# Edge-list loading in setup regrouped under one helper, with the edge weights loaded during the attention stage

A Trainium2 kernel in raw Bass, reviewed for correctness before it was run.

## The reference

~~~python
import numpy as np
import jax
import jax.numpy as jnp
def _softmax(x, axis=-1):
    return jax.nn.softmax(x, axis=axis)
def _gelu(x):
    return jax.nn.gelu(x, approximate=True)
def _silu(x):
    return jax.nn.silu(x)
def _sigmoid(x):
    return jax.nn.sigmoid(x)
def _layernorm(x, axis=-1, eps=1e-05):
    m = jnp.mean(x, axis=axis, keepdims=True)
    v = jnp.var(x, axis=axis, keepdims=True)
    return (x - m) / jnp.sqrt(v + eps)
def _scatter_add(tgt, idx, src, axis=0):
    return tgt.at[idx].add(src)
def _segment_sum(src, seg, n):
    return jax.ops.segment_sum(src, seg, n)
kernel_name = 'mk_gnn_preln_d4_gnn_r8_49657e'
def setup_inputs(seed: int=0):
    np.random.seed(seed)
    _w = jnp.asarray
    def _rec_inputs():
        import jax
        import jax.numpy as jnp
        _gk = jax.random.key(seed)
        x = -8.776e-05 + 1 * jax.random.normal(jax.random.fold_in(_gk, 1), (6250, 128), jnp.float32)
        _s = jax.random.randint(jax.random.fold_in(_gk, 2), (100000,), 0, 6250, jnp.int32)
        _d = jax.random.randint(jax.random.fold_in(_gk, 3), (100000,), 0, 6250, jnp.int32)
        _loop = jnp.arange(6250, dtype=jnp.int32)
        src = jnp.concatenate([_s, _d, _loop])
        dst = jnp.concatenate([_d, _s, _loop])
        _o = jnp.argsort(dst, stable=True)
        src = src[_o]
        dst = dst[_o]
        edge_attr_128 = -4.21973e-05 + 0.999841 * jax.random.normal(jax.random.fold_in(_gk, 12), (206250, 128), jnp.float32)
        edge_weight = jax.random.uniform(jax.random.fold_in(_gk, 14), (206250,), jnp.float32, 0.0, 0.999998)
        return (x, src, dst, edge_attr_128, edge_weight)
    x, src, dst, edge_attr_128, edge_weight = _rec_inputs()
    def _L0_gnn_setup():
        import jax, jax.numpy as jnp
        import numpy as np
        N, D, E = (5000, 128, 80000)
        key = jax.random.key(seed)
        ks = jax.random.split(key, 6)
        x = jax.random.normal(ks[0], (N, D), dtype=jnp.float32)
        edge_index = jax.random.randint(ks[1], (2, E), 0, N, dtype=jnp.int64)
        s = 1.0 / np.sqrt(D)
        Wq = jax.random.normal(ks[2], (D, D), dtype=jnp.float32) * s
        Wk = jax.random.normal(ks[3], (D, D), dtype=jnp.float32) * s
        Wv = jax.random.normal(ks[4], (D, D), dtype=jnp.float32) * s
        Wo = jax.random.normal(ks[5], (D, D), dtype=jnp.float32) * s
        return {'x': x, 'Wq': Wq, 'Wk': Wk, 'Wv': Wv, 'Wo': Wo, 'edge_index': edge_index}
    _L0_gnn_all = _L0_gnn_setup()
    _L0_gnn_in = {k: v for k, v in _L0_gnn_all.items() if k in ('Wq', 'Wk', 'Wv', 'Wo')}
    del _L0_gnn_all
    def _L1_gnn_setup():
        import jax, jax.numpy as jnp
        import numpy as np
        N_NODES = 12500
        N_EDGES = 75000
        D = 128
        key = jax.random.key(seed)
        ks = jax.random.split(key, 6)
        node_feat = jax.random.normal(ks[0], (N_NODES, D), dtype=jnp.float32)
        edge_feat = jax.random.normal(ks[1], (N_EDGES, D), dtype=jnp.float32)
        src = jax.random.randint(ks[2], (N_EDGES,), 0, N_NODES, dtype=jnp.int32)
        dst = jax.random.randint(ks[3], (N_EDGES,), 0, N_NODES, dtype=jnp.int32)
        lim = 1.0 / np.sqrt(D)
        W1 = jax.random.uniform(ks[4], (D, D), jnp.float32, -lim, lim)
        b1 = jnp.zeros((D,), jnp.float32)
        W2 = jax.random.uniform(ks[5], (D, D), jnp.float32, -lim, lim)
        b2 = jnp.zeros((D,), jnp.float32)
        return {'node_feat': node_feat, 'edge_feat': edge_feat, 'src': src, 'dst': dst, 'W1': W1, 'b1': b1, 'W2': W2, 'b2': b2}
    _L1_gnn_all = _L1_gnn_setup()
    _L1_gnn_in = {k: v for k, v in _L1_gnn_all.items() if k in ('W1', 'b1', 'W2', 'b2')}
    del _L1_gnn_all
    def _L2_gnn_setup():
        import jax, jax.numpy as jnp
        import numpy as np
        N_NODES = 12500
        IN_DIM = 128
        OUT_DIM = 128
        N_EDGES = 80000
        BN_EPS = 1e-05
        def _batchnorm(h, gamma, beta):
            mean = jnp.mean(h, axis=0)
            var = jnp.mean(jnp.square(h - mean), axis=0)
            return (h - mean) * jax.lax.rsqrt(var + BN_EPS) * gamma + beta
        key = jax.random.key(seed)
        ks = jax.random.split(key, 8)
        x = jax.random.normal(ks[0], (N_NODES, IN_DIM), dtype=jnp.float32)
        edge_index = jax.random.randint(ks[1], (2, N_EDGES), 0, N_NODES, dtype=jnp.int32)
        s1 = 1.0 / np.sqrt(IN_DIM)
        s2 = 1.0 / np.sqrt(OUT_DIM)
        w1 = jax.random.uniform(ks[2], (IN_DIM, OUT_DIM), minval=-s1, maxval=s1, dtype=jnp.float32)
        b1 = jax.random.uniform(ks[3], (OUT_DIM,), minval=-s1, maxval=s1, dtype=jnp.float32)
        w2 = jax.random.uniform(ks[4], (OUT_DIM, OUT_DIM), minval=-s2, maxval=s2, dtype=jnp.float32)
        b2 = jax.random.uniform(ks[5], (OUT_DIM,), minval=-s2, maxval=s2, dtype=jnp.float32)
        gamma1 = jnp.ones((OUT_DIM,), jnp.float32)
        beta1 = jnp.zeros((OUT_DIM,), jnp.float32)
        gamma2 = jnp.ones((OUT_DIM,), jnp.float32)
        beta2 = jnp.zeros((OUT_DIM,), jnp.float32)
        eps = jnp.zeros((1,), jnp.float32)
        return {'x': x, 'edge_index': edge_index, 'eps': eps, 'w1': w1, 'b1': b1, 'gamma1': gamma1, 'beta1': beta1, 'w2': w2, 'b2': b2, 'gamma2': gamma2, 'beta2': beta2}
    _L2_gnn_all = _L2_gnn_setup()
    _L2_gnn_in = {k: v for k, v in _L2_gnn_all.items() if k in ('eps', 'w1', 'b1', 'gamma1', 'beta1', 'w2', 'b2', 'gamma2', 'beta2')}
    del _L2_gnn_all
    def _L3_gnn_setup():
        import jax, jax.numpy as jnp
        import numpy as np
        N_NODES = 1250
        N_EDGES = 80000
        D_FEAT = 128
        key = jax.random.key(seed)
        k1, k2, k3 = jax.random.split(key, 3)
        x = jax.random.normal(k1, (N_NODES, D_FEAT), dtype=jnp.float32)
        edge_index = jax.random.randint(k2, (2, N_EDGES), 0, N_NODES, dtype=jnp.int64)
        edge_weight = jax.random.uniform(k3, (N_EDGES,), dtype=jnp.float32)
        return {'x': x, 'edge_index': edge_index, 'edge_weight': edge_weight}
    _L3_gnn_all = _L3_gnn_setup()
    _L3_gnn_in = {k: v for k, v in _L3_gnn_all.items() if k in ()}
    del _L3_gnn_all
    return {'x': x, 'src': src, 'dst': dst, 'edge_attr_128': edge_attr_128, 'edge_weight': edge_weight, 'L0_gnn_Wq': _L0_gnn_in['Wq'], 'L0_gnn_Wk': _L0_gnn_in['Wk'], 'L0_gnn_Wv': _L0_gnn_in['Wv'], 'L0_gnn_Wo': _L0_gnn_in['Wo'], 'L1_gnn_W1': _L1_gnn_in['W1'], 'L1_gnn_b1': _L1_gnn_in['b1'], 'L1_gnn_W2': _L1_gnn_in['W2'], 'L1_gnn_b2': _L1_gnn_in['b2'], 'L2_gnn_eps': _L2_gnn_in['eps'], 'L2_gnn_w1': _L2_gnn_in['w1'], 'L2_gnn_b1': _L2_gnn_in['b1'], 'L2_gnn_gamma1': _L2_gnn_in['gamma1'], 'L2_gnn_beta1': _L2_gnn_in['beta1'], 'L2_gnn_w2': _L2_gnn_in['w2'], 'L2_gnn_b2': _L2_gnn_in['b2'], 'L2_gnn_gamma2': _L2_gnn_in['gamma2'], 'L2_gnn_beta2': _L2_gnn_in['beta2']}
def reference(x, src, dst, edge_attr_128, edge_weight, L0_gnn_Wq, L0_gnn_Wk, L0_gnn_Wv, L0_gnn_Wo, L1_gnn_W1, L1_gnn_b1, L1_gnn_W2, L1_gnn_b2, L2_gnn_eps, L2_gnn_w1, L2_gnn_b1, L2_gnn_gamma1, L2_gnn_beta1, L2_gnn_w2, L2_gnn_b2, L2_gnn_gamma2, L2_gnn_beta2):
    import jax
    import jax.numpy as jnp
    def _L0_gnn_ref(x, Wq, Wk, Wv, Wo, edge_index):
        import jax, jax.numpy as jnp
        import numpy as np
        N, D, E = (5000, 128, 80000)
        num_nodes, d = x.shape
        scale = d ** (-0.5)
        sender, receiver = (edge_index[0], edge_index[1])
        Q = x @ Wq
        K = x @ Wk
        V = x @ Wv
        e = jnp.sum(Q[receiver] * K[sender], axis=-1) * scale
        m = jax.ops.segment_max(e, receiver, num_segments=num_nodes)
        m = jnp.where(jnp.isfinite(m), m, 0.0)
        w = jnp.exp(e - m[receiver])
        denom = jax.ops.segment_sum(w, receiver, num_segments=num_nodes)
        numer = jax.ops.segment_sum(w[:, None] * V[sender], receiver, num_segments=num_nodes)
        attn = jnp.where(denom[:, None] > 0, numer / jnp.maximum(denom, 1e-30)[:, None], 0.0)
        return x + attn @ Wo
    def _L1_gnn_ref(node_feat, edge_feat, src, dst, W1, b1, W2, b2):
        import jax, jax.numpy as jnp
        import numpy as np
        N_NODES = 12500
        N_EDGES = 75000
        D = 128
        m = node_feat[src] + edge_feat
        neigh = jax.ops.segment_sum(m, dst, num_segments=node_feat.shape[0])
        h = 2.0 * node_feat + neigh
        h = h @ W1 + b1
        h = jnp.where(h > 0, h, 0.01 * h)
        return h @ W2 + b2
    def _L2_gnn_ref(x, edge_index, eps, w1, b1, gamma1, beta1, w2, b2, gamma2, beta2):
        import jax, jax.numpy as jnp
        import numpy as np
        N_NODES = 12500
        IN_DIM = 128
        OUT_DIM = 128
        N_EDGES = 80000
        BN_EPS = 1e-05
        def _batchnorm(h, gamma, beta):
            mean = jnp.mean(h, axis=0)
            var = jnp.mean(jnp.square(h - mean), axis=0)
            return (h - mean) * jax.lax.rsqrt(var + BN_EPS) * gamma + beta
        row, col = (edge_index[0], edge_index[1])
        agg = jax.ops.segment_sum(x[col], row, num_segments=x.shape[0])
        h = (1.0 + eps) * x + agg
        h = jax.nn.relu(_batchnorm(h @ w1 + b1, gamma1, beta1))
        h = jax.nn.relu(_batchnorm(h @ w2 + b2, gamma2, beta2))
        return h
    def _L3_gnn_ref(x, edge_index, edge_weight):
        import jax, jax.numpy as jnp
        import numpy as np
        N_NODES = 1250
        N_EDGES = 80000
        D_FEAT = 128
        src = x[edge_index[0]]
        msg = src * edge_weight[:, None]
        out = jax.ops.segment_sum(msg, edge_index[1], num_segments=x.shape[0])
        return out
    edge_index = jnp.stack([src, dst])
    h = jnp.maximum(_layernorm(x, axis=-1), 0.0)
    x = x + _L0_gnn_ref(h, L0_gnn_Wq, L0_gnn_Wk, L0_gnn_Wv, L0_gnn_Wo, edge_index)
    h = jnp.maximum(_layernorm(x, axis=-1), 0.0)
    x = x + _L1_gnn_ref(h, edge_attr_128, src, dst, L1_gnn_W1, L1_gnn_b1, L1_gnn_W2, L1_gnn_b2)
    h = jnp.maximum(_layernorm(x, axis=-1), 0.0)
    x = x + _L2_gnn_ref(h, edge_index, L2_gnn_eps, L2_gnn_w1, L2_gnn_b1, L2_gnn_gamma1, L2_gnn_beta1, L2_gnn_w2, L2_gnn_b2, L2_gnn_gamma2, L2_gnn_beta2)
    h = jnp.maximum(_layernorm(x, axis=-1), 0.0)
    x = x + _L3_gnn_ref(h, edge_index, edge_weight)
    return x
_drawn_inputs = setup_inputs
def setup_inputs(seed=0):
    import zlib
    import numpy as np
    out = dict(_drawn_inputs(seed))
    spreads = {'L1_gnn_b1': (0.0, 0.8),
     'L1_gnn_b2': (0.0, 0.337),
     'L2_gnn_gamma1': (1.0, 0.6),
     'L2_gnn_beta1': (0.0, 0.8),
     'L2_gnn_gamma2': (1.0, 0.6),
     'L2_gnn_beta2': (0.0, 0.779)}
    factors = {'L0_gnn_Wq': 7.963, 'L0_gnn_Wk': 7.276, 'L2_gnn_b1': 8.0, 'L2_gnn_b2': 8.0}
    for name, (base, spread) in spreads.items():
        noise = np.random.default_rng([zlib.crc32(name.encode()), seed]).standard_normal(out[name].shape)
        drawn = base * np.exp(spread * noise) if base else spread * noise
        out[name] = jnp.asarray(drawn.astype(out[name].dtype))
    for name, factor in factors.items():
        out[name] = (out[name] * factor).astype(out[name].dtype)
    return out
~~~

## The kernel before

This version passed the check below.

Parts that the change does not touch are left out, as marked.

~~~python
import concourse.bass as bass
from concourse import mybir
from contextlib import ExitStack, contextmanager
F32 = mybir.dt.float32
BF16 = mybir.dt.bfloat16
I32 = mybir.dt.int32
ALU = mybir.AluOpType
ACT = mybir.ActivationFunctionType
AX = mybir.AxisListType
P = 128
D = 128
NODES = 6250
EDGES = 206250
TILES = 50
FULL_TILES = NODES // P
TAIL = NODES - FULL_TILES * P
NODES_PAD = TILES * P
CHUNKS = 8
GROUP = P * CHUNKS
GROUPS = -(-EDGES // GROUP)
FULL_GROUPS = EDGES // GROUP
TAIL_EDGES = EDGES - FULL_GROUPS * GROUP
TAIL_PARTS = TAIL_EDGES // CHUNKS
TAIL_REST = TAIL_EDGES - TAIL_PARTS * CHUNKS
WINDOW = 64
WINDOW_END = 6256
MAX_ROUNDS = NODES // WINDOW + 1
SLOTS = 3
TURNS = (GROUPS - 1) // SLOTS
assert 1 + TURNS * SLOTS == GROUPS
USES = [TURNS + 1] + [TURNS] * (SLOTS - 1)
REPLICAS = CHUNKS // 2
FAR = -1e30
FLOOR = -1e29
LN_EPS = 1e-5
BN_EPS = 1e-5
def each_group(eng, rounds, body):
    with eng.Fori(0, rounds) as r:
        body(r, 0, 0, r * GROUPS, r * USES[0], True)
        with eng.Fori(0, TURNS) as i:
            for s in range(SLOTS):
                slot = (s + 1) % SLOTS
                body(r, i * SLOTS + (s + 1), slot, r * GROUPS + i * SLOTS + (s + 1),
                     r * USES[slot] + i + (1 if slot == 0 else 0), False)
class Core:
    pass
@contextmanager
def semaphores(nc, prefix=""):
    taken = []
    def sem(name):
        taken.append(nc.alloc_semaphore(prefix + name))
        return taken[-1]
    yield sem
    nc.clear_and_free_semaphores(taken)
    nc.all_engine_barrier()
def node_rows(table):
    return (table[0:FULL_TILES * P, :].rearrange("(t p) f -> p t f", p=P),
            table[FULL_TILES * P:NODES, :])
def tile_view(buf):
    return buf[:, :].rearrange("p (t f) -> p t f", f=D)
def setup_stage(nc, c, io):
    with semaphores(nc) as sem:
        loaded, tails, stored = sem("loaded"), sem("tails"), sem("stored")
        pads_set, zeros_set, iotas_made = sem("pads_set"), sem("zeros_set"), sem("iotas_made")
        masks_cleared, masks_made = sem("masks_cleared"), sem("masks_made")
        dve_step, turned = sem("setup_dve_step"), sem("setup_turned")
        dst_i = c.temp[:, 0:GROUPS * CHUNKS].bitcast(I32)
        edge_lo = c.temp[:, 2048:2048 + 2 * P]
        edge_hi = c.temp[:, 2304:2304 + 2 * P]
        ends = c.temp[:, 2560:2564]
        top_f = c.temp[:, 2600:2600 + GROUPS]
        table_i = c.temp[:, 3000:3000 + GROUPS].bitcast(I32)
        widest = c.temp[:, 3300:3301]
        widest_i = c.temp[:, 3301:3302].bitcast(I32)
        iota_i = c.temp[:, 3400:3400 + WINDOW].bitcast(I32)
        part_i = c.temp[:, 3500:3501].bitcast(I32)
        shift_f = c.temp[:, 3501:3502]
        ps = c.psum[0]
        with nc.Block() as block:
            @block.sync
            def _(sp):
                pair = lambda a: a[0:FULL_GROUPS * GROUP].rearrange("(g p j) -> p g j", p=P, j=CHUNKS)
                whole = FULL_GROUPS * CHUNKS
                for name, src, dst in (("src", io["src"], c.src_i), ("dst", io["dst"], dst_i),
                                       ("w", io["edge_weight"], c.weight)):
                    sp.dma_start(dst[:, 0:whole].rearrange("p (g j) -> p g j", j=CHUNKS),
                                 pair(src)).then_inc(loaded, 16)
                sp.wait_ge(pads_set, 3)
                for src, dst in ((io["src"], c.src_i), (io["dst"], dst_i), (io["edge_weight"], c.weight)):
                    at = FULL_GROUPS * GROUP
                    mid = at + TAIL_PARTS * CHUNKS
                    sp.dma_start(dst[0:TAIL_PARTS, whole:whole + CHUNKS],
                                 src[at:mid].rearrange("(p j) -> p j", j=CHUNKS)).then_inc(tails, 16)
                    sp.dma_start(dst[TAIL_PARTS:TAIL_PARTS + 1, whole:whole + TAIL_REST],
                                 src[mid:EDGES].rearrange("(p j) -> p j", p=1)).then_inc(tails, 16)
                sp.wait_ge(dve_step, 8)
                sp.dma_start(c.window_table[:, :], table_i[0:MAX_ROUNDS, :]).then_inc(stored, 16)
                sp.wait_ge(stored, 16 * 2)
            @block.scalar
            def _(act):
                full, rest = node_rows(io["x"])
                act.dma_start(tile_view(c.x)[:, 0:FULL_TILES, :], full).then_inc(loaded, 16)
                for k, name in enumerate(c.weight_names):
                    act.dma_start(c.mats[:, k, :], io[name]).then_inc(loaded, 16)
                for k, name in enumerate(c.column_names):
                    act.dma_start(c.cols[:, k:k + 1],
                                  io[name].rearrange("(p o) -> p o", o=1)).then_inc(loaded, 16)
                act.dma_start(c.eps_one[:, :], io["L2_gnn_eps"].rearrange("(a b) -> a b", a=1)).then_inc(loaded, 16)
                act.wait_ge(zeros_set, 1)
                act.dma_start(c.x[0:TAIL, FULL_TILES * D:(FULL_TILES + 1) * D], rest).then_inc(loaded, 16)
                act.wait_ge(zeros_set, 2)
                act.dma_start(c.table[NODES:NODES_PAD, :].rearrange("(p a) f -> p (a f)", a=2),
                              c.zeros2[0:(NODES_PAD - NODES) // 2, :]).then_inc(stored, 16)
            @block.gpsimd
            def _(pool):
# ... lines 116 to 121 left out
                nc.gpsimd.affine_select(out=c.before[:, :], in_=c.before[:, :], compare_op=ALU.is_ge, fill=1.0,
                                        base=0, pattern=[[1, P]], channel_multiplier=-1).then_inc(masks_made, 1)
                nc.gpsimd.iota(iota_i, [[1, WINDOW]], base=0, channel_multiplier=0).then_inc(iotas_made, 1)
                nc.gpsimd.iota(part_i, [[1, 1]], base=0, channel_multiplier=1).then_inc(iotas_made, 1)
            @block.vector
            def _(dve):
                done = [0]
                def link(ins):
                    done[0] += 1
                    ins.then_inc(dve_step, 1)
                    dve.wait_ge(dve_step, done[0])
                nc.vector.memset(c.x[:, FULL_TILES * D:], 0.0).then_inc(zeros_set, 1)
                nc.vector.memset(c.zeros2[:, :], 0.0).then_inc(zeros_set, 1)
                whole = FULL_GROUPS * CHUNKS
                nc.vector.memset(c.src_i[:, whole:], 0).then_inc(pads_set, 1)
                nc.vector.memset(dst_i[:, whole:], NODES).then_inc(pads_set, 1)
                nc.vector.memset(c.weight[:, whole:], 0.0).then_inc(pads_set, 1)
                nc.vector.memset(edge_lo[:, :], 0.0)
                link(nc.vector.memset(edge_hi[:, :], 0.0))
                dve.wait_ge(loaded, 16 * c.setup_loads)
                dve.wait_ge(tails, 16 * 6)
                link(nc.vector.tensor_copy(c.dst[:, :], dst_i))
                by_group = c.dst[:, :].rearrange("p (g j) -> p g j", j=CHUNKS)
                nc.vector.tensor_reduce(edge_lo[:, 0:GROUPS], by_group, AX.X, ALU.min)
                link(nc.vector.tensor_reduce(edge_hi[:, 0:GROUPS], by_group, AX.X, ALU.max))
                dve.wait_ge(turned, 1)
                for k, op in enumerate((ALU.min, ALU.min, ALU.max, ALU.max)):
                    last = nc.vector.tensor_reduce(ends[:, k:k + 1], ps[:, k * P:(k + 1) * P], AX.X, op)
                link(last)
                dve.wait_ge(turned, 2)
                nc.vector.tensor_copy(c.first[:, :], ps[:, 0:GROUPS])
                link(nc.vector.tensor_copy(top_f, ps[:, 2 * P:2 * P + GROUPS]))
                dve.wait_ge(iotas_made, 2)
                nc.vector.tensor_copy(c.iota0[:, :], iota_i)
                nc.vector.tensor_scalar(c.dump[:, :], part_i, float(NODES), None, ALU.add)
                nc.vector.tensor_scalar(shift_f, part_i, float(WINDOW), None, ALU.mult)
                link(nc.vector.tensor_tensor(top_f, top_f, c.first[:, :], ALU.subtract))
                link(nc.vector.tensor_reduce(widest, top_f, AX.X, ALU.max))
                link(nc.vector.tensor_scalar(table_i, c.first[:, :], shift_f, float(WINDOW_END), ALU.add, ALU.min))
                link(nc.vector.tensor_copy(widest_i, widest))
                link(nc.vector.tensor_scalar(c.rounds_i[:, :], widest_i, 6, None, ALU.arith_shift_right))
                link(nc.vector.tensor_scalar(c.rounds_i[:, :], c.rounds_i[:, :], 1.0, None, ALU.add))
            @block.tensor
            def _(pe):
                pe.wait_ge(masks_made, 2)
                pe.wait_ge(dve_step, 3)
                for k, part in enumerate((edge_lo[:, 0:P], edge_lo[:, P:2 * P], edge_hi[:, 0:P], edge_hi[:, P:2 * P])):
                    last = nc.tensor.transpose(ps[:, k * P:(k + 1) * P], part, c.ident[:, :])
                last.then_inc(turned, 1)
                pe.wait_ge(dve_step, 4)
# ... lines 172 to 174 left out
                last.then_inc(turned, 1)
def project_stage(nc, c, name, weight, source, evacuate, columns=NODES_PAD, before=None):
    step = 512
    parts = [(a, min(step, columns - a)) for a in range(0, columns, step)]
    banks = 4
    with semaphores(nc, name + "_") as sem:
        product_ready, product_taken = sem("product_ready"), sem("product_taken")
        with nc.Block() as block:
            @block.tensor
            def _(pe):
                for k, (a, n) in enumerate(parts):
                    if k >= banks:
                        pe.wait_ge(product_taken, k - banks + 1)
                    nc.tensor.matmul(c.psum[k % banks][:, 0:n], weight, source[:, a:a + n],
                                     start=True, stop=True).then_inc(product_ready, 1)
            @block.scalar
# ... lines 191 to 214 left out
def normalise_stage(nc, c, name, keep_x=False):
    parts = 5
    width = TILES // parts
    with semaphores(nc, name + "_") as sem:
        summed, scaled, centred, squared, spread = (sem("summed"), sem("scaled"), sem("centred"), sem("squared"), sem("spread"))
        rooted, inverted, normal, stored = sem("rooted"), sem("inverted"), sem("normal"), sem("stored")
        x3, h3, q3 = tile_view(c.x), tile_view(c.rows2), tile_view(c.rows1)
        with nc.Block() as block:
# ... lines 223 to 246 left out
            def _(act):
                for k in range(parts):
                    act.wait_ge(centred, k + 1)
                    w = slice(k * width * D, (k + 1) * width * D)
                    nc.scalar.activation(c.rows1[:, w], c.rows2[:, w], ACT.Square).then_inc(squared, 1)
                act.wait_ge(spread, parts)
                nc.scalar.activation(c.stat_a[:, :], c.stat_b[:, :], ACT.Sqrt, scale=1.0 / D,
                                     bias=c.eps_col[:, :]).then_inc(rooted, 1)
            @block.sync
            def _(sp):
                sp.wait_ge(normal, parts)
                full, rest = node_rows(c.table)
                sp.dma_start(full, h3[:, 0:FULL_TILES, :]).then_inc(stored, 16)
                sp.dma_start(rest, h3[0:TAIL, FULL_TILES, :]).then_inc(stored, 16)
                if keep_x:
                    sp.dma_start(c.x_store[:, :], c.x[:, :]).then_inc(stored, 16)
                sp.wait_ge(stored, 48 if keep_x else 32)
def windows_program(sp, c, rounds_done, windows_loaded, r):
    sp.wait_ge(rounds_done, r + 1)
    sp.dma_start(c.window[:, :], c.window_table[bass.ds(r, 1), :]).then_inc(windows_loaded, 16)
def attention_stage(nc, c):
    gt, h_sum = c.x, c.pair
    with semaphores(nc, "a_") as sem:
        rounds_done, windows_loaded, gate = sem("rounds_done"), sem("windows_loaded"), c.gate
        idx_loaded = [sem(f"idx_loaded{s}") for s in range(SLOTS)]
        rows_gathered = [sem(f"rows_gathered{s}") for s in range(SLOTS)]
        half_turned, half_copied, weights_summed = sem("half_turned"), sem("half_copied"), sem("weights_summed")
        rows_turned, turned_copied, scores_ready = sem("rows_turned"), sem("turned_copied"), sem("scores_ready")
        mismatch_ready, masked, chunks_maxed = sem("mismatch_ready"), sem("masked"), sem("chunks_maxed")
        maxima_turned, maxima_found, maxima_spread = sem("maxima_turned"), sem("maxima_found"), sem("maxima_spread")
        maxima_new, maxima_step, maxima_kept, shifted = sem("maxima_new"), sem("maxima_step"), sem("maxima_kept"), sem("shifted")
        weights_ready, weighted, rescaled, added = sem("weights_ready"), sem("weighted"), sem("rescaled"), sem("added")
        replicas_cleared, cleared, iota_moved = sem("replicas_cleared"), sem("cleared"), sem("iota_moved")
        psT, psS, psM, psV = c.psum_wide[0], c.psum[4], c.psum[5], c.psum[6]
        mism, B, W = c.onehot[:, 0:512], c.onehot[:, 512:1024], c.onehot[:, 1024:1536]
        B3 = B.rearrange("p (j w) -> p j w", w=WINDOW)
        W3 = W.rearrange("p (j w) -> p j w", w=WINDOW)
        S3 = psS[:, :].rearrange("p (j w) -> p j w", w=WINDOW)
        small = c.small
        bm, mnew, mg = small[:, 0:P], small[:, P:P + WINDOW], small[:, 192:193]
        mstep = [small[:, 256 + 64 * s:320 + 64 * s] for s in range(SLOTS)]
        wsum = c.onehot[:, 512 * SLOTS:512 * SLOTS + WINDOW]
        mscale = [small[:, 448 + 64 * s:512 + 64 * s] for s in range(SLOTS)]
        with nc.Block() as block:
            @block.sync
            def _(sp):
                rounds = sp.value_load(c.rounds_i[0:1, 0:1], min_val=1, max_val=MAX_ROUNDS)
                def body(r, g, slot, t, use, first):
                    if first:
                        windows_program(sp, c, rounds_done, windows_loaded, r)
                    sp.wait_ge(rows_turned, t + 1)
                    sp.dma_start(c.idx[:, slot, :], c.src_i[:, bass.ds(g * CHUNKS, CHUNKS)]).then_inc(idx_loaded[slot], 16)
                each_group(sp, rounds, body)
            @block.gpsimd
# ... lines 301 to 345 left out
                    if not first:
                        weigh((slot + SLOTS - 1) % SLOTS, t - 1)
                    pe.wait_ge(chunks_maxed, t + 1)
                    nc.tensor.transpose(psM[:, 0:P], bm, c.ident[:, :]).then_inc(maxima_turned, 1)
                    pe.wait_ge(maxima_found, t + 1)
                    nc.tensor.transpose(psM[:, P:2 * P], mg.to_broadcast([P, P]), c.ident[:, :]).then_inc(maxima_spread, 1)
                with pe.Fori(0, rounds) as r:
                    body(r, 0, 0, r * GROUPS, r * USES[0], True)
                    with pe.Fori(0, TURNS) as i:
                        for s in range(SLOTS):
                            slot = (s + 1) % SLOTS
                            body(r, i * SLOTS + (s + 1), slot, r * GROUPS + i * SLOTS + (s + 1),
                                 r * USES[slot] + i + (1 if slot == 0 else 0), False)
                    weigh((GROUPS - 1) % SLOTS, r * GROUPS + (GROUPS - 1))
            @block.scalar
            def _(act):
                act.sem_inc(turned_copied, 1)
                for rep in c.replicas:
                    act.dma_start(rep[:, :].rearrange("(t p) f -> p t f", p=P),
                                  c.zeros[:, :].unsqueeze(1).to_broadcast([P, TILES, D])).then_inc(replicas_cleared, 16)
                rounds = act.value_load(c.rounds_i[0:1, 0:1], min_val=1, max_val=MAX_ROUNDS)
                def body(r, g, slot, t, use, first):
                    mid = CHUNKS * P // 2
                    act.wait_ge(half_turned, t + 1)
                    act.wait_ge(scores_ready, t + 1)
                    nc.scalar.activation(c.turned[:, 0:mid], psT[:, 0:mid], ACT.Copy).then_inc(half_copied, 1)
                    act.wait_ge(rows_turned, t + 1 + SLOTS)
                    nc.scalar.activation(c.turned[:, mid:], psT[:, mid:], ACT.Copy).then_inc(turned_copied, 1)
                    act.wait_ge(shifted, t + 1)
                    nc.scalar.activation(mscale[slot], mstep[slot], ACT.Exp)
                    act.wait_ge(weighted, t + SLOTS)
                    nc.scalar.activation(W, B, ACT.Exp).then_inc(weights_ready, 1)
                each_group(act, rounds, body)
                act.wait_ge(replicas_cleared, 16 * REPLICAS)
            @block.vector
            def _(dve):
                dve.sem_inc(masked, 1)
                dve.sem_inc(added, 1)
                nc.vector.memset(c.pair[:, :], 0.0).then_inc(cleared, 1)
                nc.vector.memset(c.maxima[:, :], FLOOR).then_inc(cleared, 1)
                nc.vector.tensor_copy(c.iota[:, :], c.iota0[:, :]).then_inc(cleared, 1)
                nc.vector.memset(bm, FLOOR).then_inc(cleared, 1)
                dve.wait_ge(cleared, 4)
                dve.sem_inc(rounds_done, 1)
                rounds = dve.value_load(c.rounds_i[0:1, 0:1], min_val=1, max_val=MAX_ROUNDS)
                both = c.pair[:, :].rearrange("p (k n) -> p k n", k=2)
                def sum_weights(t):
                    dve.wait_ge(weights_ready, t + 1)
                    nc.vector.tensor_reduce(wsum, W.rearrange("p (j w) -> p w j", w=WINDOW), AX.X,
                                            ALU.add).then_inc(weights_summed, 1)
                def add(g, slot, t):
                    base = dve.value_load(c.window[0:1, bass.ds(g, 1)], min_val=0, max_val=WINDOW_END)
                    dve.wait_ge(weights_ready, t + 1)
                    nc.vector.tensor_tensor(both[:, :, bass.ds(base, WINDOW)], both[:, :, bass.ds(base, WINDOW)],
                                            mscale[slot].unsqueeze(1).to_broadcast([P, 2, WINDOW]),
# ... lines 401 to 406 left out
                def body(r, g, slot, t, use, first):
# ... lines 408 to 410 left out
                    nc.vector.scalar_tensor_tensor(
                        out=mism.rearrange("p (j w) -> p j w", w=WINDOW),
                        in0=c.iota[:, :].unsqueeze(1).to_broadcast([P, CHUNKS, WINDOW]),
                        scalar=c.first[:, bass.ds(g, 1)],
                        in1=c.dst[:, bass.ds(g * CHUNKS, CHUNKS)].unsqueeze(2).to_broadcast([P, CHUNKS, WINDOW]),
                        op0=ALU.add, op1=ALU.not_equal).then_inc(mismatch_ready, 1)
                    if not first:
# ... lines 418 to 458 left out
def sum_stage(nc, c, name, acc, edge_features=None, weighted_edges=False):
    with semaphores(nc, name + "_") as sem:
# ... lines 461 to 469 left out
        with nc.Block() as block:
            @block.sync
            def _(sp):
                rounds = sp.value_load(c.rounds_i[0:1, 0:1], min_val=1, max_val=MAX_ROUNDS)
                def body(r, g, slot, t, use, first):
                    if first:
                        windows_program(sp, c, rounds_done, windows_loaded, r)
                    sp.wait_ge(rows_seen, t + 1)
                    sp.dma_start(c.idx[:, slot, :], c.src_i[:, bass.ds(g * CHUNKS, CHUNKS)]).then_inc(idx_loaded[slot], 16)
                each_group(sp, rounds, body)
            if edge_features is not None:
                @block.scalar
                def _(act):
                    rounds = act.value_load(c.rounds_i[0:1, 0:1], min_val=1, max_val=MAX_ROUNDS)
                    def load(g, slot, t, last):
                        act.wait_ge(messages_ready, t + 1)
                        if not last:
                            act.dma_start(c.features[:, slot, :, :],
                                          edge_features[bass.ds(g * GROUP, GROUP), :].rearrange("(p j) f -> p j f", j=CHUNKS)
                                          ).then_inc(features_loaded[slot], 16)
                            return
                        at, mid = FULL_GROUPS * GROUP, FULL_GROUPS * GROUP + TAIL_PARTS * CHUNKS
                        act.dma_start(c.features[0:TAIL_PARTS, slot, :, :],
                                      edge_features[at:mid, :].rearrange("(p j) f -> p j f", j=CHUNKS)
                                      ).then_inc(features_loaded[slot], 16)
                        act.dma_start(c.features[TAIL_PARTS:TAIL_PARTS + 1, slot, 0:TAIL_REST, :],
                                      edge_features[mid:EDGES, :].rearrange("(p j) f -> p j f", p=1)
                                      ).then_inc(features_loaded[slot], 16)
                    with act.Fori(0, rounds) as r:
# ... lines 499 to 534 left out
            def _(dve):
# ... lines 536 to 551 left out
                def body(r, g, slot, t, use, first):
# ... lines 553 to 555 left out
                    made = nc.vector.scalar_tensor_tensor(
                        out=hot[slot],
                        in0=c.iota[:, :].unsqueeze(1).to_broadcast([P, CHUNKS, WINDOW]),
                        scalar=c.first[:, bass.ds(g, 1)],
                        in1=c.dst[:, bass.ds(g * CHUNKS, CHUNKS)].unsqueeze(2).to_broadcast([P, CHUNKS, WINDOW]),
                        op0=ALU.add, op1=ALU.is_equal)
                    if weighted_edges:
                        made.then_inc(match_ready, 1)
                        dve.wait_ge(match_ready, t + 1)
                        nc.vector.tensor_tensor(hot[slot], hot[slot],
                                                c.weight[:, bass.ds(g * CHUNKS, CHUNKS)].unsqueeze(2).to_broadcast([P, CHUNKS, WINDOW]),
                                                ALU.mult).then_inc(onehot_ready, 1)
                    else:
# ... lines 569 to 593 left out
def scatter_stage(nc, c):
    with semaphores(nc, "s_") as sem:
        rounds_done, windows_loaded, gate = sem("rounds_done"), sem("windows_loaded"), c.gate
        h_loaded = [sem(f"h_loaded{s}") for s in range(SLOTS)]
        PER_GROUP = 16 * (CHUNKS // REPLICAS)
# ... lines 599 to 614 left out
        with nc.Block() as block:
# ... lines 616 to 707 left out
            def _(dve):
# ... lines 709 to 713 left out
                def body(r, g, slot, t, use, first):
                    nc.vector.tensor_copy(now, c.src_i[:, bass.ds(g * CHUNKS, CHUNKS)]).then_inc(source_ready, 1)
                    dve.wait_ge(counts_ready, t + 1)
                    nc.vector.scalar_tensor_tensor(
                        out=hot3,
                        in0=c.iota[:, :].unsqueeze(1).to_broadcast([P, CHUNKS, WINDOW]),
                        scalar=c.first[:, bass.ds(g, 1)],
                        in1=c.dst[:, bass.ds(g * CHUNKS, CHUNKS)].unsqueeze(2).to_broadcast([P, CHUNKS, WINDOW]),
                        op0=ALU.add, op1=ALU.is_equal).then_inc(onehot_ready, 1)
                    dve.wait_ge(source_ready, t + 1)
# ... lines 724 to 754 left out
def divide_stage(nc, c):
    num, den = c.pair[:, 0:NODES_PAD], c.pair[:, NODES_PAD:]
    with semaphores(nc, "divide_") as sem:
        guarded, inverted, divided, x_back = sem("guarded"), sem("inverted"), sem("divided"), sem("x_back")
        with nc.Block() as block:
# ... lines 760 to 767 left out
            def _(sp):
                sp.dma_start(c.x[:, :], c.x_store[:, :]).then_inc(x_back, 16)
                sp.wait_ge(x_back, 16)
def leaky_stage(nc, c, buf):
    with semaphores(nc) as sem:
        leaked = sem("leaked")
        with nc.Block() as block:
            @block.vector
            def _(dve):
                nc.vector.scalar_tensor_tensor(out=buf, in0=buf, scalar=0.01, in1=buf, op0=ALU.mult,
                                               op1=ALU.max).then_inc(leaked, 1)
                dve.wait_ge(leaked, 1)
def gather_replicas_stage(nc, c):
    halves = [c.pair[:, 0:NODES_PAD], c.pair[:, NODES_PAD:]]
    with semaphores(nc, "replicas_") as sem:
        loaded = [sem(f"loaded{k}") for k in range(2)]
        summed, first_loaded = sem("summed"), sem("first_loaded")
        rows = [rep[:, :].rearrange("(t p) f -> p t f", p=P) for rep in c.replicas]
        with nc.Block() as block:
            @block.sync
            def _(sp):
                sp.dma_start(tile_view(c.rows2), rows[0]).then_inc(first_loaded, 16)
                for k in range(1, REPLICAS):
                    if k >= 3:
                        sp.wait_ge(summed, k - 2)
                    sp.dma_start(halves[k % 2].rearrange("p (t f) -> p t f", f=D), rows[k]).then_inc(loaded[k % 2], 16)
            @block.vector
            def _(dve):
                dve.wait_ge(first_loaded, 16)
                for k in range(1, REPLICAS):
                    dve.wait_ge(loaded[k % 2], 16 * ((k + 1) // 2))
                    nc.vector.tensor_tensor(c.rows2[:, :], c.rows2[:, :], halves[k % 2], ALU.add).then_inc(summed, 1)
                    dve.wait_ge(summed, k)
def one_plus_eps_stage(nc, c):
    with semaphores(nc, "eps_") as sem:
        spread, made = sem("spread"), sem("made")
        with nc.Block() as block:
# ... lines 805 to 808 left out
            def _(dve):
# ... lines 810 to 812 left out
                dve.wait_ge(made, 2)
def batchnorm_stage(nc, c, name, buf, gamma, beta):
    pieces = 25
    width = NODES // pieces
# ... lines 817 to 819 left out
    with semaphores(nc, name + "_") as sem:
        piece_done, aggregated, rooted, scaled, applied, step = (sem("piece_done"), sem("aggregated"), sem("rooted"),
                                                                sem("scaled"), sem("applied"), sem("step"))
        with nc.Block() as block:
            @block.vector
            def _(dve):
                for k in range(pieces):
                    nc.vector.bn_stats(stats[:, 6 * k:6 * k + 6], buf[:, k * width:(k + 1) * width]).then_inc(piece_done, 1)
                dve.wait_ge(piece_done, pieces)
                nc.vector.bn_aggr(mv, stats).then_inc(aggregated, 1)
# ... lines 830 to 838 left out
            def _(act):
                act.wait_ge(aggregated, 1)
                nc.scalar.activation(root, mv[:, 1:2], ACT.Sqrt, bias=c.eps_col[:, :]).then_inc(rooted, 1)
                act.wait_ge(scaled, 1)
                nc.scalar.activation(buf, buf, ACT.Relu, scale=scale, bias=shift).then_inc(applied, 1)
                act.wait_ge(applied, 1)
def store_stage(nc, c, out):
    with semaphores(nc) as sem:
        stored = sem("out_stored")
        with nc.Block() as block:
            @block.sync
            def _(sp):
                full, rest = node_rows(out)
                sp.dma_start(full, tile_view(c.x)[:, 0:FULL_TILES, :]).then_inc(stored, 16)
                sp.dma_start(rest, tile_view(c.x)[0:TAIL, FULL_TILES, :]).then_inc(stored, 16)
                sp.wait_ge(stored, 32)
def gnn_program(nc, io, out):
    c = Core()
    with ExitStack() as ctx:
        sb = lambda n, shape, dt=F32: ctx.enter_context(nc.sbuf_tensor(n, shape, dt))
        c.gate = ctx.enter_context(nc.semaphore("gate"))
        c.x = sb("x_rows", [P, NODES_PAD])
        c.ht = sb("h_columns", [P, NODES_PAD])
        c.pair = sb("pair", [P, 2 * NODES_PAD])
        c.maxima = sb("maxima", [P, NODES_PAD])
        c.rows1 = c.pair[:, NODES_PAD:]
        c.rows2 = c.maxima
        c.temp = c.ht
        c.src_i = sb("src_i", [P, GROUPS * CHUNKS], I32)
        c.dst = sb("dst", [P, GROUPS * CHUNKS])
        c.weight = sb("edge_w", [P, GROUPS * CHUNKS])
        c.first = sb("first_dst", [P, GROUPS])
        c.window = sb("window", [1, GROUPS], I32)
# ... lines 872 to 877 left out
        c.small = sb("small", [P, 640])
        c.ident = sb("ident", [P, P])
        c.ones = sb("ones", [P, P])
        c.zeros2 = sb("zeros", [P, 2 * D])
        c.zeros = c.zeros2[:, 0:D]
        c.before = sb("before", [P, P])
        c.iota0 = sb("iota0", [P, WINDOW])
        c.iota = sb("iota", [P, WINDOW])
        c.dump = sb("dump", [P, 1])
        c.stat_a = sb("stat_a", [P, TILES])
        c.stat_b = sb("stat_b", [P, TILES])
        c.eps_col = sb("eps_col", [P, 1])
        c.eps_plus = sb("eps_plus", [P, 1])
        c.eps_one = sb("eps_one", [1, 1])
        c.weight_names = ["L0_gnn_Wq", "L0_gnn_Wk", "L0_gnn_Wv", "L0_gnn_Wo", "L1_gnn_W1", "L1_gnn_W2",
                          "L2_gnn_w1", "L2_gnn_w2"]
        c.column_names = ["L1_gnn_b1", "L1_gnn_b2", "L2_gnn_b1", "L2_gnn_gamma1", "L2_gnn_beta1",
                          "L2_gnn_b2", "L2_gnn_gamma2", "L2_gnn_beta2"]
        c.mats = sb("mats", [P, len(c.weight_names), D])
        c.cols = sb("cols", [P, len(c.column_names)])
        c.setup_loads = 3 + 1 + len(c.weight_names) + len(c.column_names) + 1 + 1
        ps = ctx.enter_context(nc.psum_tensor("ps", [P, 8, 512], F32))
        c.psum = [ps[:, k, :] for k in range(8)]
        flat = ps[:, :, :].rearrange("p b n -> p (b n)")
        c.psum_wide = [flat[:, 1024 * k:1024 * (k + 1)] for k in range(4)]
        c.table = nc.dram_tensor("h_table", (NODES_PAD, D), F32).ap()
        c.x_store = nc.dram_tensor("x_store", (P, NODES_PAD), F32).ap()
        c.window_table = nc.dram_tensor("window_table", (MAX_ROUNDS, GROUPS), I32).ap()
        c.replicas = [nc.dram_tensor(f"replica{j}", (NODES_PAD, D), F32).ap() for j in range(REPLICAS)]
        mat = lambda n: c.mats[:, c.weight_names.index(n), :]
        col = lambda n: c.cols[:, c.column_names.index(n):c.column_names.index(n) + 1]
        ht, num, acc2 = c.ht, c.pair[:, 0:NODES_PAD], c.pair[:, NODES_PAD:]
        add_to_x = lambda cols, p: nc.vector.tensor_tensor(c.x[:, cols], c.x[:, cols], p, ALU.add)
        to_ht = lambda cols, p: nc.vector.tensor_copy(ht[:, cols], p)
        setup_stage(nc, c, io)
        one_plus_eps_stage(nc, c)
        normalise_stage(nc, c, "n0", keep_x=True)
        turn_stage(nc, c, "t0", c.rows2, to_ht)
        wkt = c.small[:, 0:P]
        with semaphores(nc) as sem:
            wk_turned, wk_copied = sem("wk_turned"), sem("wk_copied")
            with nc.Block() as block:
                @block.tensor
                def _(pe):
                    nc.tensor.transpose(c.psum[0][:, 0:P], mat("L0_gnn_Wk"), c.ident[:, :]).then_inc(wk_turned, 1)
                @block.vector
                def _(dve):
                    dve.wait_ge(wk_turned, 1)
                    nc.vector.tensor_copy(wkt, c.psum[0][:, 0:P]).then_inc(wk_copied, 1)
                    dve.wait_ge(wk_copied, 1)
        project_stage(nc, c, "q", mat("L0_gnn_Wq"), ht, lambda s, p: nc.scalar.activation(num[:, s], p, ACT.Copy))
        project_stage(nc, c, "g", wkt, num,
                      lambda s, p: nc.scalar.activation(c.x[:, s], p, ACT.Copy, scale=float(D) ** -0.5))
        attention_stage(nc, c)
        divide_stage(nc, c)
        project_stage(nc, c, "v", mat("L0_gnn_Wv"), num, lambda s, p: nc.scalar.activation(acc2[:, s], p, ACT.Copy))
        project_stage(nc, c, "o", mat("L0_gnn_Wo"), acc2, lambda s, p: nc.scalar.activation(num[:, s], p, ACT.Copy))
        with semaphores(nc) as sem:
            h_added = sem("h_added")
            with nc.Block() as block:
                @block.vector
                def _(dve):
                    nc.vector.tensor_tensor(num, num, ht[:, :], ALU.add).then_inc(h_added, 1)
                    dve.wait_ge(h_added, 1)
        turn_stage(nc, c, "b0", num, add_to_x)
        normalise_stage(nc, c, "n1")
        turn_stage(nc, c, "t1", c.rows2, to_ht)
        sum_stage(nc, c, "m1", num, edge_features=io["edge_attr_128"])
        project_stage(nc, c, "p1", mat("L1_gnn_W1"), num,
                      lambda s, p: nc.scalar.activation(acc2[:, s], p, ACT.Identity, bias=col("L1_gnn_b1")))
        leaky_stage(nc, c, acc2)
        project_stage(nc, c, "p2", mat("L1_gnn_W2"), acc2,
                      lambda s, p: nc.scalar.activation(num[:, s], p, ACT.Identity, bias=col("L1_gnn_b2")))
        turn_stage(nc, c, "b1", num, add_to_x)
        normalise_stage(nc, c, "n2")
# ... lines 953 to 955 left out
        turn_stage(nc, c, "a2", c.rows2,
                   lambda cols, p: nc.vector.scalar_tensor_tensor(out=num[:, cols], in0=ht[:, cols],
                                                                  scalar=c.eps_plus[:, :], in1=p,
                                                                  op0=ALU.mult, op1=ALU.add))
        project_stage(nc, c, "p3", mat("L2_gnn_w1"), num,
                      lambda s, p: nc.scalar.activation(acc2[:, s], p, ACT.Identity, bias=col("L2_gnn_b1")))
        batchnorm_stage(nc, c, "bn1", acc2, col("L2_gnn_gamma1"), col("L2_gnn_beta1"))
        project_stage(nc, c, "p4", mat("L2_gnn_w2"), acc2,
                      lambda s, p: nc.scalar.activation(num[:, s], p, ACT.Identity, bias=col("L2_gnn_b2")))
        batchnorm_stage(nc, c, "bn2", num, col("L2_gnn_gamma2"), col("L2_gnn_beta2"))
        turn_stage(nc, c, "b2", num, add_to_x)
# ... lines 967 to 970 left out
_INS = ["x", "src", "dst", "edge_attr_128", "edge_weight", "L0_gnn_Wq", "L0_gnn_Wk", "L0_gnn_Wv", "L0_gnn_Wo",
        "L1_gnn_W1", "L1_gnn_b1", "L1_gnn_W2", "L1_gnn_b2", "L2_gnn_eps", "L2_gnn_w1", "L2_gnn_b1",
        "L2_gnn_gamma1", "L2_gnn_beta1", "L2_gnn_w2", "L2_gnn_b2", "L2_gnn_gamma2", "L2_gnn_beta2"]
def kernel(**inputs):
# ... lines 975 to 978 left out
    nc = _bacc.Bacc("TRN2", target_bir_lowering=False, num_devices=1)
    arrays, io = {}, {}
    for name in _INS:
        a = _np.ascontiguousarray(inputs[name])
        arrays[f"in_{name}_dram"] = a
        io[name] = nc.dram_tensor(f"in_{name}_dram", a.shape, _mybir.dt.from_np(a.dtype), kind="ExternalInput").ap()
    out = nc.dram_tensor("out_dram", (NODES, D), _mybir.dt.float32, kind="ExternalOutput").ap()
    gnn_program(nc, io, out)
    r = _run(nc, [arrays], core_ids=[0])
    return r.results[0]["out_dram"]
~~~

## The change

The setup stage loads `dst` first, because the window table depends on it, then `src`. Each goes in as three pieces produced by a shared helper, `edge_parts`. The edge weights are not used before the last layer, so their load moves to the Activation queue at the start of the attention stage, where it runs beside that stage's long compute. Semaphore counts are adjusted so that each stage still waits for everything it issued.

~~~diff
--- before.py
+++ after.py
@@ -55,13 +55,20 @@
     nc.all_engine_barrier()
 def node_rows(table):
     return (table[0:FULL_TILES * P, :].rearrange("(t p) f -> p t f", p=P),
             table[FULL_TILES * P:NODES, :])
+def edge_parts(values, buf):
+    whole, at = FULL_GROUPS * CHUNKS, FULL_GROUPS * GROUP
+    mid = at + TAIL_PARTS * CHUNKS
+    return ((buf[:, 0:whole].rearrange("p (g j) -> p g j", j=CHUNKS),
+             values[0:at].rearrange("(g p j) -> p g j", p=P, j=CHUNKS)),
+            (buf[0:TAIL_PARTS, whole:whole + CHUNKS], values[at:mid].rearrange("(p j) -> p j", j=CHUNKS)),
+            (buf[TAIL_PARTS:TAIL_PARTS + 1, whole:whole + TAIL_REST], values[mid:EDGES].rearrange("(p j) -> p j", p=1)))
 def tile_view(buf):
     return buf[:, :].rearrange("p (t f) -> p t f", f=D)
 def setup_stage(nc, c, io):
     with semaphores(nc) as sem:
-        loaded, tails, stored = sem("loaded"), sem("tails"), sem("stored")
+        loaded, edges_loaded, stored = sem("loaded"), sem("edges_loaded"), sem("stored")
         pads_set, zeros_set, iotas_made = sem("pads_set"), sem("zeros_set"), sem("iotas_made")
         masks_cleared, masks_made = sem("masks_cleared"), sem("masks_made")
         dve_step, turned = sem("setup_dve_step"), sem("setup_turned")
         dst_i = c.temp[:, 0:GROUPS * CHUNKS].bitcast(I32)
@@ -78,22 +85,12 @@
         ps = c.psum[0]
         with nc.Block() as block:
             @block.sync
             def _(sp):
-                pair = lambda a: a[0:FULL_GROUPS * GROUP].rearrange("(g p j) -> p g j", p=P, j=CHUNKS)
-                whole = FULL_GROUPS * CHUNKS
-                for name, src, dst in (("src", io["src"], c.src_i), ("dst", io["dst"], dst_i),
-                                       ("w", io["edge_weight"], c.weight)):
-                    sp.dma_start(dst[:, 0:whole].rearrange("p (g j) -> p g j", j=CHUNKS),
-                                 pair(src)).then_inc(loaded, 16)
                 sp.wait_ge(pads_set, 3)
-                for src, dst in ((io["src"], c.src_i), (io["dst"], dst_i), (io["edge_weight"], c.weight)):
-                    at = FULL_GROUPS * GROUP
-                    mid = at + TAIL_PARTS * CHUNKS
-                    sp.dma_start(dst[0:TAIL_PARTS, whole:whole + CHUNKS],
-                                 src[at:mid].rearrange("(p j) -> p j", j=CHUNKS)).then_inc(tails, 16)
-                    sp.dma_start(dst[TAIL_PARTS:TAIL_PARTS + 1, whole:whole + TAIL_REST],
-                                 src[mid:EDGES].rearrange("(p j) -> p j", p=1)).then_inc(tails, 16)
+                for src, dst in ((io["dst"], dst_i), (io["src"], c.src_i)):
+                    for to, part in edge_parts(src, dst):
+                        sp.dma_start(to, part).then_inc(edges_loaded, 16)
                 sp.wait_ge(dve_step, 8)
                 sp.dma_start(c.window_table[:, :], table_i[0:MAX_ROUNDS, :]).then_inc(stored, 16)
                 sp.wait_ge(stored, 16 * 2)
             @block.scalar
@@ -138,9 +135,9 @@
                 nc.vector.memset(c.weight[:, whole:], 0.0).then_inc(pads_set, 1)
                 nc.vector.memset(edge_lo[:, :], 0.0)
                 link(nc.vector.memset(edge_hi[:, :], 0.0))
                 dve.wait_ge(loaded, 16 * c.setup_loads)
-                dve.wait_ge(tails, 16 * 6)
+                dve.wait_ge(edges_loaded, 16 * 6)
                 link(nc.vector.tensor_copy(c.dst[:, :], dst_i))
                 by_group = c.dst[:, :].rearrange("p (g j) -> p g j", j=CHUNKS)
                 nc.vector.tensor_reduce(edge_lo[:, 0:GROUPS], by_group, AX.X, ALU.min)
                 link(nc.vector.tensor_reduce(edge_hi[:, 0:GROUPS], by_group, AX.X, ALU.max))
@@ -263,9 +260,9 @@
                 sp.wait_ge(stored, 48 if keep_x else 32)
 def windows_program(sp, c, rounds_done, windows_loaded, r):
     sp.wait_ge(rounds_done, r + 1)
     sp.dma_start(c.window[:, :], c.window_table[bass.ds(r, 1), :]).then_inc(windows_loaded, 16)
-def attention_stage(nc, c):
+def attention_stage(nc, c, edge_weight):
     gt, h_sum = c.x, c.pair
     with semaphores(nc, "a_") as sem:
         rounds_done, windows_loaded, gate = sem("rounds_done"), sem("windows_loaded"), c.gate
         idx_loaded = [sem(f"idx_loaded{s}") for s in range(SLOTS)]
@@ -275,8 +272,9 @@
         mismatch_ready, masked, chunks_maxed = sem("mismatch_ready"), sem("masked"), sem("chunks_maxed")
         maxima_turned, maxima_found, maxima_spread = sem("maxima_turned"), sem("maxima_found"), sem("maxima_spread")
         maxima_new, maxima_step, maxima_kept, shifted = sem("maxima_new"), sem("maxima_step"), sem("maxima_kept"), sem("shifted")
         weights_ready, weighted, rescaled, added = sem("weights_ready"), sem("weighted"), sem("rescaled"), sem("added")
+        weights_of_edges_loaded = sem("weights_of_edges_loaded")
         replicas_cleared, cleared, iota_moved = sem("replicas_cleared"), sem("cleared"), sem("iota_moved")
         psT, psS, psM, psV = c.psum_wide[0], c.psum[4], c.psum[5], c.psum[6]
         mism, B, W = c.onehot[:, 0:512], c.onehot[:, 512:1024], c.onehot[:, 1024:1536]
         B3 = B.rearrange("p (j w) -> p j w", w=WINDOW)
@@ -362,8 +360,10 @@
                 act.sem_inc(turned_copied, 1)
                 for rep in c.replicas:
                     act.dma_start(rep[:, :].rearrange("(t p) f -> p t f", p=P),
                                   c.zeros[:, :].unsqueeze(1).to_broadcast([P, TILES, D])).then_inc(replicas_cleared, 16)
+                for to, part in edge_parts(edge_weight, c.weight):
+                    act.dma_start(to, part).then_inc(weights_of_edges_loaded, 16)
                 rounds = act.value_load(c.rounds_i[0:1, 0:1], min_val=1, max_val=MAX_ROUNDS)
                 def body(r, g, slot, t, use, first):
                     mid = CHUNKS * P // 2
                     act.wait_ge(half_turned, t + 1)
@@ -376,8 +376,9 @@
                     act.wait_ge(weighted, t + SLOTS)
                     nc.scalar.activation(W, B, ACT.Exp).then_inc(weights_ready, 1)
                 each_group(act, rounds, body)
                 act.wait_ge(replicas_cleared, 16 * REPLICAS)
+                act.wait_ge(weights_of_edges_loaded, 16 * 3)
             @block.vector
             def _(dve):
                 dve.sem_inc(masked, 1)
                 dve.sem_inc(added, 1)
@@ -894,9 +895,9 @@
         c.column_names = ["L1_gnn_b1", "L1_gnn_b2", "L2_gnn_b1", "L2_gnn_gamma1", "L2_gnn_beta1",
                           "L2_gnn_b2", "L2_gnn_gamma2", "L2_gnn_beta2"]
         c.mats = sb("mats", [P, len(c.weight_names), D])
         c.cols = sb("cols", [P, len(c.column_names)])
-        c.setup_loads = 3 + 1 + len(c.weight_names) + len(c.column_names) + 1 + 1
+        c.setup_loads = 1 + len(c.weight_names) + len(c.column_names) + 1 + 1
         ps = ctx.enter_context(nc.psum_tensor("ps", [P, 8, 512], F32))
         c.psum = [ps[:, k, :] for k in range(8)]
         flat = ps[:, :, :].rearrange("p b n -> p (b n)")
         c.psum_wide = [flat[:, 1024 * k:1024 * (k + 1)] for k in range(4)]
@@ -927,9 +928,9 @@
                     dve.wait_ge(wk_copied, 1)
         project_stage(nc, c, "q", mat("L0_gnn_Wq"), ht, lambda s, p: nc.scalar.activation(num[:, s], p, ACT.Copy))
         project_stage(nc, c, "g", wkt, num,
                       lambda s, p: nc.scalar.activation(c.x[:, s], p, ACT.Copy, scale=float(D) ** -0.5))
-        attention_stage(nc, c)
+        attention_stage(nc, c, io["edge_weight"])
         divide_stage(nc, c)
         project_stage(nc, c, "v", mat("L0_gnn_Wv"), num, lambda s, p: nc.scalar.activation(acc2[:, s], p, ACT.Copy))
         project_stage(nc, c, "o", mat("L0_gnn_Wo"), acc2, lambda s, p: nc.scalar.activation(num[:, s], p, ACT.Copy))
         with semaphores(nc) as sem:
~~~

## The check

The check is the build for the chip, then a run in the instruction-level simulator with its race detector on. The run must end, and the outputs must be finite and agree with the reference within bounds. The ways it can end:

A. it passes
B. a data race: two accesses to the same memory (SBUF, PSUM or DRAM) that nothing orders, a PSUM bank conflict among them
C. a semaphore race: a wait that different increments can meet, or an increment or clear that is not ordered with a wait and can change what the wait sees
D. deadlock or hang: instructions wait on each other for ever, whether the build finds the cycle, the simulator stops, or the run times out
E. NaN or inf turns up in an output or on the way
F. wrong values: finite, but they differ from the reference by more than the check allows
G. a read of memory that was never written or still holds another tile's data, or an access out of bounds
H. the build refuses the kernel: no space, an operand or instruction that the hardware rules do not allow, or a check of the builder such as low-precision accumulation
I. the chip stops the program with an error

## The review, before the run

**Geometry.** `FULL_GROUPS` = 206250 // 1024 = 201, so `whole` = 1608 and `at` = 205824. The tail has 426 edges, giving `TAIL_PARTS` = 53, `TAIL_REST` = 2 and `mid` = 206248. `edge_parts` yields three pieces: columns 0:1608 on all partitions, 1608:1616 on partitions 0–52, and 1608:1610 on partition 53. They are disjoint and lie inside the 1616-column buffers. The slices and rearranges match the removed code. Argument order is right: `edge_parts(values, buf)` returns (buffer, source), and `dma_start(to, part)` takes the destination first. Dtypes match (int32 for `src` and `dst`, fp32 for weights), so no casting DMA lands on a hardware queue.

**`edges_loaded`.** Two arrays times three pieces at 16 each give 96. DVE's `dve.wait_ge(edges_loaded, 16 * 6)` is the full total, so no partial set of completions can meet it.

**`loaded`.** The three edge loads no longer increment it. What remains is the x body, 8 matrices, 8 columns, eps and the x tail, which is 19. The new `setup_loads` is 1 + 8 + 8 + 1 + 1 = 19, so the wait is 304 and is exact.

**Pads against tails.** SP now waits `pads_set` ≥ 3 before any edge load. The three increments come from DVE memsets with no wait in front of them, so no cycle forms. The `dst_i` and `src_i` tail DMAs still follow their memsets. The later `sp.wait_ge(dve_step, 8)` is met by the eighth `link`, the one on `table_i`, as before.

**`c.weight`.** This is the place that deserves the least trust, since its write moved across stages.
- The pad memset stays in setup and is counted in `pads_set`, which SP waits for before the closing `all_engine_barrier`. It is therefore ordered before the Activation DMAs in attention.
- Those DMAs cover only real edges, so the zero pads in group 201 survive.
- The shown reader is `sum_stage` under `weighted_edges`, the last layer. `m1` is called without that flag. Nothing visible in setup, normalise, turn, project or attention reads or aliases `c.weight`. It is a separate SBUF tensor that already had to hold its data for the whole run.
- Completion is caught by `act.wait_ge(weights_of_edges_loaded, 16 * 3)` at the end of the Activation program. The stage cannot clear the semaphore or release later readers before the data lands.

**Activation queue in attention.** The weight DMAs sit after `turned_copied` is incremented and after the four replica clears, and before the loop. No wait separates them, so they cannot block the loop's handshakes. Sharing a queue with the replica clears does no harm, because destinations and semaphores differ. `replicas_cleared` still totals 64. Three DMAs run outside `Fori`, so they do not repeat per round.

**Descriptors.** The body load has 128 × 201 = 25728 runs of 32 bytes, about 1608 per engine over 16 engines. That is far below the 65,535-per-engine limit in the Trainium skill's page "DMA: Bandwidth & Descriptors", and it is the shape the SP queue carried before.

**Semaphore budget.** Attention holds about 32 semaphores plus `gate`, one more than before. Setup's count is unchanged. `edges_loaded` and `a_weights_of_edges_loaded` clash with no visible name.

**DVE reads after loading.** `c.dst` is copied from `dst_i` only after both waits, and the reductions follow a `link`. `src_i` is next used by the index loads of later stages, past a barrier.

**Numerics.** No arithmetic changed, and the same bytes arrive in the same places.

**Left open.** Some stage bodies are not shown. An unseen early reader of `c.weight`, or a leftover use of `tails`, would break this, but nothing suggests either.

A 94%, B 2%, C 1%, D 1%, E 0.3%, F 0.7%, G 0.5%, H 0.4%, I 0.1%

Forecast: A

## The result

The version passed the check.

## Which parts matter

Each of these was run through the same check:

- the change without its part at lines 366 to 380 (from `rounds = act.value_load(c.rounds_i[0:1, 0:1], min_val=1, max_val=MAX_R`) of the kernel before: read memory that it had not written, or went out of bounds ("RuntimeError: Attempt to read data for sbuf tensor edge_w (id: 12) accessed memory that's uninitialized")

## Why

The change moves three DMAs that fill `c.weight` out of setup and into the attention stage, and regroups the `dst` and `src` loads under new counts. It depends on three things: the weights are still written before they are read, the pad columns survive, and every wait equals what is now issued.

**The moved load is the only writer of the real weights.** In setup the one write to `c.weight` that remains is `nc.vector.memset(c.weight[:, whole:], 0.0)`, which covers columns 1608 to 1615. In the printed code, columns 0 to 1607 come only from `act.dma_start(to, part).then_inc(weights_of_edges_loaded, 16)` in attention. The run without the part at lines 366 to 380, which takes out this load and its closing wait together, stopped with "Attempt to read data for sbuf tensor edge_w (id: 12) accessed memory that's uninitialized". So later code does read this buffer, and nothing else had filled the bytes it read. The message does not name the reader. The one printed is the `weighted_edges` multiply in `sum_stage`, which fits the layer that uses edge weights.

**Load before read.** The Activation program ends with `act.wait_ge(weights_of_edges_loaded, 16 * 3)`. `edge_parts` yields three pieces at 16 each, so 48 is the full total. The semaphores are then cleared and `nc.all_engine_barrier()` follows, and later stages start behind it. A version with the load kept and only this wait dropped was not run. By the code, the stage could then clear the semaphore and go on with the DMAs in flight.

**Pad memset before load.** SP runs `sp.wait_ge(pads_set, 3)`, and setup closes with the all-engine barrier, so the memset precedes the attention DMAs. The tail pieces overwrite columns 1608:1616 on partitions 0 to 52 and columns 1608:1610 on partition 53. The other pads keep their zero. Issuing the tail loads of `dst` or `src` ahead of the wait would let DMA and memset touch the same bytes unordered (not run).

**Counts in setup.** `loaded` is now raised by the x body, 8 matrices, 8 columns, eps and the x tail, 19 DMAs. `c.setup_loads` is 1 + 8 + 8 + 1 + 1 = 19, so DVE waits for 304. With the old leading 3 kept it would wait for 352 and never continue (not run). `edges_loaded` gets two arrays of three pieces, 96, matching `dve.wait_ge(edges_loaded, 16 * 6)`.

**No cycle from the new order.** SP now waits for the pads before any edge load. The three memsets that raise `pads_set` stand ahead of every DVE wait, so DVE needs nothing from SP to raise it. The eighth `link` is the one on `table_i`, so `sp.wait_ge(dve_step, 8)` still means what it meant.

**Activation order.** `act.sem_inc(turned_copied, 1)` stands ahead of the weight DMAs, no wait is placed among them, and they run once, outside the round loop.

The evidence does not settle which single line of the removed part matters for ordering, nor whether the move saves time.

## On a chip

A simulator pass does not show how the three DMAs land against real timing. The full-count wait of 48 agrees with the Trainium skill's page "DMA: Bandwidth & Descriptors", which says that an intermediate value of a DMA's semaphore does not tell which bytes have landed. Whether loading the weights beside the attention stage is faster on a chip rests on nothing shown.

## The review in hindsight

The review forecast a pass, and it passed. It chose the right place as least trusted: "`c.weight`. This is the place that deserves the least trust, since its write moved across stages." The deciding step was closing that place from both sides. The pad memset is ordered by `pads_set` and the barrier, and the load is ordered by "`act.wait_ge(weights_of_edges_loaded, 16 * 3)` at the end of the Activation program".

The run with the part left out agrees that the attention load is needed: without it the read finds uninitialised memory in `edge_w`. That supports the review's reading of which writes remain, although the review never said outright that columns 0 to 1607 now have no other writer. The recount of `setup_loads` from 22 to 19 was also done against the DMAs themselves rather than taken from the diff. No real flaw shows in the steps that carried the forecast.

## What to carry to other kernels

When a load moves from one stage to another, list every remaining writer of the buffer by column range and check that the first reader is ordered after the new place by a wait, or by a barrier behind that wait; here, with the moved load and its wait taken out, the simulator stopped on uninitialised memory. Then recount each semaphore on both sides, the one the load left and the one it joined. For several DMAs in flight together on one semaphore, wait for the full total before anything reads the data and before the stage ends, since the Trainium skill's page "DMA: Bandwidth & Descriptors" says that a partial count does not tell which data has landed.
